# A change to a kernel

A Trainium2 kernel in raw Bass. Each change is traced through the code before it is run; then its result is given, and at the end why.

## The inputs

The reference program's inputs, by name, type and shape:

~~~text
r_dense_features: float32 [2048, 128]
ids: int32 [2048, 26]
tbl_0: float32 [12500, 128]
tbl_1: float32 [125000, 128]
tbl_2: float32 [1000, 128]
tbl_3: float32 [12500, 128]
tbl_4: float32 [1000, 128]
tbl_5: float32 [12500, 128]
tbl_6: float32 [1000, 128]
tbl_7: float32 [1000, 128]
tbl_8: float32 [1000, 128]
tbl_9: float32 [1250, 128]
tbl_10: float32 [1000, 128]
tbl_11: float32 [1250, 128]
tbl_12: float32 [12500, 128]
tbl_13: float32 [1250, 128]
tbl_14: float32 [1000, 128]
tbl_15: float32 [12500, 128]
tbl_16: float32 [1000, 128]
tbl_17: float32 [1250, 128]
tbl_18: float32 [1000, 128]
tbl_19: float32 [12500, 128]
tbl_20: float32 [12500, 128]
tbl_21: float32 [1000, 128]
tbl_22: float32 [12500, 128]
tbl_23: float32 [12500, 128]
tbl_24: float32 [1000, 128]
tbl_25: float32 [1000, 128]
W_top1: float32 [607, 512]
b_top1: float32 [512]
W_top2: float32 [512, 256]
b_top2: float32 [256]
W_top3: float32 [256, 1]
~~~

## The kernel

This version passes the check below. Lines that stand in the diff are not repeated here, as marked.

~~~python
from contextlib import ExitStack
import numpy as np
import concourse.bass as bass
from concourse import mybir
ALU = mybir.AluOpType
ACT = mybir.ActivationFunctionType
F32 = mybir.dt.float32
F32R = mybir.dt.float32r
I32 = mybir.dt.int32
P = 128
FEATURES = 26
VECTORS = FEATURES + 1
SLOT = 32
QUAD = P // SLOT
GROUPS = 4
JJ = -(-VECTORS // GROUPS)
SUBS = 2
TILE = SUBS * P
BATCHES = 4
# ... lines 20 to 47 stand in the diff
def build_dlrm_tower(nc, ids, looked_ids, dense, tables, small_tables, w1_pairs, w1_dense, b1, w2, b2, w3, eye,
                     row_numbers, out):
    tiles = dense.shape[0] // TILE
    ctx = ExitStack()
    with ctx:
        def sb(name, shape, dt):
            return ctx.enter_context(nc.sbuf_tensor(name, shape, dt))
        def psum(name, shape):
            return ctx.enter_context(nc.psum_tensor(name, shape, F32))
        def sem(name):
# ... lines 58 to 63 stand in the diff
        w2_hi = sb("w2_hi", [P, M1, UPPER2], F32R)
        w2_lo = sb("w2_lo", [P, M1, UPPER2], F32R)
        w3_sb = sb("w3_sb", [P, M2], F32)
        b1_sb = sb("b1_sb", [P, M1], F32)
        b2_sb = sb("b2_sb", [P, M2], F32)
        eye_sb = sb("eye_sb", [P, P], F32)
        rown_sb = sb("rown_sb", [P, CHUNKS], F32)
        table_hi = sb("table_hi", [P, NL, CHUNKS, P], F32R)
# ... lines 72 to 78 stand in the diff
        x_lo = sb("x_lo", [P, TILE], F32R)
        pairs_hi = sb("pairs_hi", [P, JJ, TILE], F32R)
        pairs_lo = sb("pairs_lo", [P, JJ, TILE], F32R)
        r1_hi = sb("r1_hi", [P, M1, TILE], F32R)
        r1_lo = sb("r1_lo", [P, M1, TILE], F32R)
        work = sb("work", [P, SUBS * JJ * P + (M1 + M2 + 1) * TILE], F32)
        at = SUBS * JJ * P
        pairs = [work[:, u * JJ * P:(u + 1) * JJ * P].rearrange("p (k s) -> p k s", k=JJ)
                 for u in range(SUBS)]
        r1 = work[:, at:at + M1 * TILE].rearrange("p (m s) -> p m s", m=M1)
        r2 = work[:, at + M1 * TILE:at + (M1 + M2) * TILE].rearrange("p (m s) -> p m s", m=M2)
# ... lines 90 to 111 stand in the diff
        rows_in = [sem(f"rows_in{u}") for u in range(SUBS)]
        rows_used = [sem(f"rows_used{u}") for u in range(SUBS)]
        gathering = sem("gathering")
        spread_in = sem("spread_in")
        onehot_made = sem("onehot_made")
        onehot_used = sem("onehot_used")
        turned = [sem(f"turned{b}") for b in range(2)]
        vectors_out = [sem(f"vectors_out{b}") for b in range(2)]
        x_hi_out = sem("x_hi_out")
        products = [sem(f"products{b}") for b in range(2)]
        act_moved = sem("act_moved")
        dve_moved = sem("dve_moved")
        pairs_hi_out = sem("pairs_hi_out")
        pairs_split = sem("pairs_split")
        layer = [sem(f"layer{b}") for b in range(2)]
        layer_read = [sem(f"layer_read{b}") for b in range(2)]
        r1_split = sem("r1_split")
        stored = sem("stored")
        y_sent = sem("y_sent")
# ... lines 131 to 168 stand in the diff
                for u in range(SUBS):
                    pool.wait_ge(idx_in[u], t * 16 + 16)
                    pool.wait_ge(rows_used[u], t + FREE)
                    pool.sem_inc(gathering, 1)
                    for n, f in enumerate(GATHERED):
                        nc.gpsimd.indirect_dma_start(
                            rows[u][:, n, :], None, tables[f],
                            bass.IndirectOffsetOnAxis(ap=idx[u][:, f:f + 1], axis=0),
                        ).then_inc(rows_in[u], 16)
# ... lines 178 to 185 stand in the diff
                    bank_free(t, b)
                to = ps_v[bank_of(b)][:, (l % 2) * TILE:(l % 2 + 1) * TILE]
# ... lines 188 to 223 stand in the diff
                for n, (stationary, moving) in enumerate(terms):
                    last = nc.tensor.matmul(ps_h[bank][0:m, 0:TILE], stationary, moving,
                                            start=n == 0, stop=n == len(terms) - 1)
                last.then_inc(layer[bank], 1)
            def three(w_hi, w_lo, a_hi, a_lo):
# ... lines 229 to 235 stand in the diff
                    terms += three(w1_hi[:, k, c], w1_lo[:, k, c], pairs_hi[:, k, :], pairs_lo[:, k, :])
                tower_step(t, m, terms)
            def layer2(t, m):
                if m == 0:
                    pe.wait_ge(r1_split, t * M1 + M1)
                c = slice(m * P, m * P + P)
                terms = []
                for k in range(M1):
                    terms += three(w2_hi[:, k, c], w2_lo[:, k, c], r1_hi[:, k, :], r1_lo[:, k, :])
                tower_step(t, M1 + m, terms)
            def layer3(t):
# ... lines 247 to 275 stand in the diff
                layer2(tiles - 1, m)
# ... lines 277 to 286 stand in the diff
        def share(u, k, s, g):
            n = len(range(g, VECTORS, GROUPS))
            frm = ps_g[k % 2][SLOT * s:SLOT * s + SLOT, :, s * VECTORS + g:(s + 1) * VECTORS:GROUPS]
            first = k * BQ * QUAD + s
            to = pairs[u][SLOT * g:SLOT * g + SLOT, 0:n, first:first + (BQ - 1) * QUAD + 1:QUAD]
            return to, frm.rearrange("p q j -> p j q")
        @block.scalar
# ... lines 294 to 308 stand in the diff
                act.wait_ge(products[k % 2], t * (SUBS * 2) + (u * 2 + k // 2 + 1))
                for s in ACT_SAMPLES:
# ... lines 311 to 320 stand in the diff
                frm = ps_h[bank][:, 0:TILE]
                if step < M1:
                    bias = b1_sb[:, step:step + 1]
                    nc.scalar.activation(r1[:, step, :], frm, ACT.Relu, bias=bias)
                    last = nc.scalar.activation(r1_hi[:, step, :], frm, ACT.Relu, bias=bias)
                elif step < M1 + M2:
                    m = step - M1
                    last = nc.scalar.activation(r2[:, m, :], frm, ACT.Relu, bias=b2_sb[:, m:m + 1])
                else:
# ... lines 330 to 418 stand in the diff
                    nc.vector.tensor_copy(to, frm).then_inc(vectors_out[1], 1)
            def dense_out(t, u):
                dve.wait_ge(x_hi_out, t * SUBS + (u + 1))
                nc.vector.tensor_tensor(x_lo[:, u * P:(u + 1) * P], vectors[:, u * P:(u + 1) * P, VECTORS - 1],
                                        x_hi[:, u * P:(u + 1) * P].bitcast(F32), ALU.subtract)
            def move(t, u, k):
                dve.wait_ge(products[k % 2], t * (SUBS * 2) + (u * 2 + k // 2 + 1))
                for s in DVE_SAMPLES:
# ... lines 427 to 436 stand in the diff
                nc.vector.tensor_tensor(r1_lo[:, m, :], r1[:, m, :], r1_hi[:, m, :].bitcast(F32),
# ... lines 438 to 507 stand in the diff
    row = {}
    at = P + FEATURES
    for i in range(FEATURES):
        row[i, FEATURES] = P + i
        for j in range(i + 1, FEATURES):
            row[i, j] = at
            at += 1
    where = np.full((JJ, GROUPS, SLOT), -1)
    for j in range(VECTORS):
        for i in range(j):
            where[j // GROUPS, j % GROUPS, i] = row[min(ORDER[i], ORDER[j]), max(ORDER[i], ORDER[j])]
    return where.reshape(JJ, P)
def kernel(**inputs):
    import concourse.bacc as bacc
    from concourse.bass_utils import run_bass_kernel_spmd
    a = {k: np.asarray(v) for k, v in inputs.items()}
    where = pair_rows()
    w1 = a["W_top1"]
    w1_pairs = np.zeros((JJ, P, UPPER1), w1.dtype)
    w1_pairs[where >= 0] = w1[where[where >= 0]]
    small = np.zeros((NL, CHUNKS * P, P), np.float32)
    for l, f in enumerate(LOOKED_UP):
        small[l, :len(a[f"tbl_{f}"])] = a[f"tbl_{f}"]
    data = {
        "ids": a["ids"],
        "looked_ids": np.ascontiguousarray(a["ids"][:, LOOKED_UP].T),
        "dense": a["r_dense_features"],
        "small_tables": np.ascontiguousarray(small.reshape(NL, CHUNKS, P, P).transpose(2, 0, 1, 3)),
        "w1_pairs": np.ascontiguousarray(w1_pairs.transpose(1, 0, 2)),
        "w1_dense": np.stack([w1[:P], w1[-P:]], axis=1),
        "b1": np.ascontiguousarray(a["b_top1"].reshape(M1, P).T),
        "w2": a["W_top2"],
        "b2": np.ascontiguousarray(a["b_top2"].reshape(M2, P).T),
        "w3": np.ascontiguousarray(a["W_top3"].reshape(M2, P).T),
        "eye": np.eye(P, dtype=np.float32),
        "row_numbers": np.arange(CHUNKS * P, dtype=np.float32).reshape(CHUNKS, P).T.copy(),
    }
    for f in GATHERED:
        data[f"tbl_{f}"] = a[f"tbl_{f}"]
    nc = bacc.Bacc("TRN2", target_bir_lowering=False, num_devices=1)
    d = {k: nc.dram_tensor(f"in_{k}", v.shape, mybir.dt.from_np(v.dtype), kind="ExternalInput").ap()
         for k, v in data.items()}
    out = nc.dram_tensor("out_y", (a["ids"].shape[0], 1), F32, kind="ExternalOutput").ap()
    build_dlrm_tower(nc, d["ids"], d["looked_ids"], d["dense"], {f: d[f"tbl_{f}"] for f in GATHERED}, d["small_tables"],
                     d["w1_pairs"], d["w1_dense"], d["b1"], d["w2"], d["b2"], d["w3"], d["eye"],
                     d["row_numbers"], out)
    r = run_bass_kernel_spmd(nc, [{f"in_{k}": v for k, v in data.items()}], core_ids=[0])
    return r.results[0]["out_y"]
~~~

## The check

Each version is built for the chip and then run in the instruction-level simulator with its race detector on. The run must end, and the outputs must be finite and agree with the reference within bounds. A version can fail by a data race, a semaphore race, a deadlock, NaN or inf, wrong values, a read of memory that it has not written, or a refusal by the build. The simulator fills memory that was never written with NaN and refuses most reads of bytes that still belong to an earlier tile. The race detector takes semaphore waits and drains, with what follows from them, as order. Queue order serves between TensorE's matmuls and transposes, except in the row-tile case below; on another engine it does not order a compute instruction's write after an earlier compute instruction's read, whatever the distance. It also counts as data races, when nothing orders them, two engines on one PSUM bank and 32-partition quadrant, reads included; two matmuls from different row tiles of one tiling mode into one bank and quadrant; and two Pool instructions in which different Q7 cores both read or both write the same 16 partitions, the cores being counted from each operand's start partition. A wait on an engine's compute instruction covers its earlier compute instructions. Most reads of SBUF or PSUM bytes last written under another tensor's name are refused, padding included.

## Change 1, to the kernel above

~~~diff
--- before.py
+++ after.py
@@ -20,28 +20,35 @@
 BQ = P // QUAD // BATCHES
 UPPER1, UPPER2 = 512, 256
 M1, M2 = UPPER1 // P, UPPER2 // P
-LOOKED_UP = [2, 4, 6, 7, 8, 10]
+LOOKED_UP = [2, 4, 6, 7, 8]
 GATHERED = [f for f in range(FEATURES) if f not in LOOKED_UP]
 ORDER = LOOKED_UP + GATHERED + [FEATURES]
 NL, NG = len(LOOKED_UP), len(GATHERED)
 CHUNKS = 8
 HALVES = 2
 HC = CHUNKS // HALVES
-LB = NL // 2
+RING = 2
+LB = -(-NL // 2)
 GB = -(-(NG + 1) // 4)
 BLOCKS = LB + SUBS * GB
+TURNED_AFTER_STEP = [[0, 1], [2, 3], [4, 5]]
+TURNED_AFTER_BATCH = [[], [], [], [0, 1, 2, 3, 4, 5]]
 ACT_SAMPLES, DVE_SAMPLES = (0, 1, 2), (3,)
 FREE = 1
 BANKS = 2
 def gathered_block(u, g):
-    return g if u == 0 else GB + LB + g
+    return LB + u * GB + g
 def looked_up_block(l):
-    return GB + l // 2
+    return l // 2
+def ends_block(l):
+    return l % 2 == 1 or l == NL - 1
 LAST_OF_ROWS = [gathered_block(u, GB - 1) for u in range(SUBS)]
 def bank_of(block):
     return block % 2
 def blocks_in(bank, blocks=BLOCKS):
     return (blocks - bank + 1) // 2
+def bank_uses(t, block):
+    return t * blocks_in(bank_of(block)) + blocks_in(bank_of(block), block)
 def gathered_vectors(g):
     return range(4 * g, min(4 * g + 4, NG + 1))
 STEPS = M1 + M2 + 1
@@ -58,6 +65,8 @@
             return ctx.enter_context(nc.semaphore(name))
         w1_hi = sb("w1_hi", [P, JJ, UPPER1], F32R)
         w1_lo = sb("w1_lo", [P, JJ, UPPER1], F32R)
+        wd_raw = sb("wd_raw", [P, 2, UPPER1], F32)
+        w2_raw = sb("w2_raw", [P, M1, UPPER2], F32)
         wd_sum = sb("wd_sum", [P, UPPER1], F32)
         wd_hi = sb("wd_hi", [P, UPPER1], F32R)
         wd_lo = sb("wd_lo", [P, UPPER1], F32R)
@@ -72,7 +81,7 @@
         table_lo = sb("table_lo", [P, NL, CHUNKS, P], F32R)
         idx = [sb(f"idx{u}", [P, FEATURES], I32) for u in range(SUBS)]
         spread = sb("spread", [P, NL, TILE], I32)
-        onehot = sb("onehot", [P, CHUNKS, TILE], F32R)
+        onehot = sb("onehot", [P, RING, CHUNKS, TILE], F32R)
         rows = [sb(f"rows{u}", [P, NG + 1, P], F32) for u in range(SUBS)]
         vectors = sb("vectors", [P, TILE, SLOT], F32)
         x_hi = sb("x_hi", [P, TILE], F32R)
@@ -90,22 +99,25 @@
         y = work[0:1, at + (M1 + M2) * TILE:at + (M1 + M2 + 1) * TILE]
         w1_raw = work[:, 0:JJ * UPPER1].rearrange("p (k n) -> p k n", k=JJ)
         stage = vectors[:].rearrange("p s v -> p (s v)")
-        table_raw = stage[:, 0:NL * CHUNKS * P].rearrange("p (f c d) -> p f c d", f=NL, c=CHUNKS)
-        at = NL * CHUNKS * P
-        wd_raw = stage[:, at:at + 2 * UPPER1].rearrange("p (c n) -> p c n", c=2)
-        w2_raw = stage[:, at + 2 * UPPER1:at + 2 * UPPER1 + M1 * UPPER2].rearrange("p (k n) -> p k n", k=M1)
+        one = CHUNKS * P
+        in_vectors = [stage[:, i * one:(i + 1) * one] for i in range(2)]
+        in_rows = [rows[1][:].rearrange("p v d -> p (v d)")[:, i * one:(i + 1) * one] for i in range(2)]
+        in_work = [work[:, i * one:(i + 1) * one] for i in range(NL - 4)]
+        table_raw = [x.rearrange("p (c d) -> p c d", c=CHUNKS) for x in in_vectors + in_rows + in_work]
         ps_v = [psum(f"ps_v{b}", [P, 512]) for b in range(2)]
         ps_g = [psum(f"ps_g{b}", [P, BQ, P]) for b in range(2)]
         ps_h = [psum(f"ps_h{b}", [P, 512]) for b in range(2)]
-        constants_in = sem("constants_in")
-        tables_in = sem("tables_in")
+        rown_in = sem("rown_in")
+        eye_in = sem("eye_in")
+        table_in = [sem(f"table_in{l}") for l in range(NL)]
         small_weights_in = sem("small_weights_in")
         w1_in = sem("w1_in")
         rounded = sem("rounded")
         summed = sem("summed")
-        tables_split = sem("tables_split")
+        table_split = sem("table_split")
+        work_free = sem("work_free")
         weights_split = sem("weights_split")
-        stage_read = sem("stage_read")
+        w1_split = sem("w1_split")
         pads_zeroed = sem("pads_zeroed")
         idx_in = [sem(f"idx_in{u}") for u in range(SUBS)]
         dense_in = [sem(f"dense_in{u}") for u in range(SUBS)]
@@ -131,38 +143,61 @@
         block = ctx.enter_context(nc.Block())
         @block.sync
         def _(sp):
-            def load_spread(t):
-                sp.dma_start(spread[:], looked_ids[:, bass.ds(t * TILE, TILE)].partition_broadcast(P)
-                             ).then_inc(spread_in, 16)
-            def load_idx(t, u):
-                sp.dma_start(idx[u][:], ids[bass.ds(t * TILE + u * P, P), :]).then_inc(idx_in[u], 16)
-            def load_dense(t, u):
-                sp.dma_start(rows[u][:, NG, :], dense[bass.ds(t * TILE + u * P, P), :]
-                             ).then_inc(dense_in[u], 16)
-            def store(t):
+            def samples(x, n, ahead, u=0, count=TILE):
+                return x[ahead * TILE + u * P:, :][bass.ds(n * TILE, count), :]
+            def load_spread(n, ahead):
+                sp.dma_start(spread[:], looked_ids[:, ahead * TILE:][:, bass.ds(n * TILE, TILE)]
+                             .partition_broadcast(P)).then_inc(spread_in, 16)
+            def load_idx(n, ahead, u):
+                sp.dma_start(idx[u][:], samples(ids, n, ahead, u, P)).then_inc(idx_in[u], 16)
+            def load_dense(n, ahead, u):
+                sp.dma_start(rows[u][:, NG, :], samples(dense, n, ahead, u, P)).then_inc(dense_in[u], 16)
+            def store(n, ahead):
                 bank = (STEPS - 1) % 2
-                sp.wait_ge(layer_read[bank], t * blocks_in(bank, STEPS) + (blocks_in(bank, STEPS) + FREE))
-                sp.dma_start(out[bass.ds(t * TILE, TILE), :].rearrange("b o -> o b"), y).then_inc(stored, 16)
-                sp.wait_ge(stored, t * 16 + 16)
+                sp.wait_ge(layer_read[bank], n * blocks_in(bank, STEPS)
+                           + ((ahead + 1) * blocks_in(bank, STEPS) + FREE))
+                sp.dma_start(samples(out, n, ahead).rearrange("b o -> o b"), y).then_inc(stored, 16)
+                sp.wait_ge(stored, n * 16 + (ahead + 1) * 16)
                 sp.sem_inc(y_sent, 1)
             sp.sem_inc(y_sent, FREE)
-            for u in range(SUBS):
-                load_idx(0, u)
-            load_spread(0)
-            sp.dma_start(rown_sb[:], row_numbers).then_inc(constants_in, 16)
-            sp.dma_start(eye_sb[:], eye).then_inc(constants_in, 16)
-            for u in range(SUBS):
-                load_dense(0, u)
-            with sp.Fori(0, tiles - 1) as t:
-                sp.wait_ge(onehot_made, t * (NL * HALVES) + NL * HALVES)
-                load_spread(t + 1)
-                for u in range(SUBS):
-                    sp.wait_ge(rows_in[u], t * (16 * NG) + 16 * NG)
-                    load_idx(t + 1, u)
-                    sp.wait_ge(rows_used[u], t + (1 + FREE))
-                    load_dense(t + 1, u)
-                store(t)
-            store(tiles - 1)
+            load_idx(0, 0, 0)
+            load_spread(0, 0)
+            sp.dma_start(rown_sb[:], row_numbers).then_inc(rown_in, 16)
+            for l in range(NL):
+                sp.dma_start(table_raw[l], small_tables[:, l]).then_inc(table_in[l], 16)
+                if l == 1:
+                    load_idx(0, 0, 1)
+                    sp.dma_start(eye_sb[:], eye).then_inc(eye_in, 16)
+                if l == 3:
+                    sp.dma_start(wd_raw[:], w1_dense).then_inc(small_weights_in, 16)
+                    sp.dma_start(w2_raw[:], w2.rearrange("(k p) n -> p k n", p=P)).then_inc(small_weights_in, 16)
+            load_dense(0, 0, 0)
+            sp.wait_ge(rows_used[1], FREE)
+            load_dense(0, 0, 1)
+            sp.wait_ge(work_free, 1)
+            sp.dma_start(w1_raw, w1_pairs).then_inc(w1_in, 16)
+            def load_next(n, ahead, u):
+                sp.wait_ge(rows_in[u], n * (16 * NG) + ahead * (16 * NG))
+                load_idx(n, ahead, u)
+                sp.wait_ge(rows_used[u], n + (ahead + FREE))
+                load_dense(n, ahead, u)
+            def load_next_spread(n, ahead):
+                sp.wait_ge(onehot_made, n * (NL * HALVES) + ahead * (NL * HALVES))
+                load_spread(n, ahead)
+            load_next(0, 1, 0)
+            load_next_spread(0, 1)
+            load_next(0, 1, 1)
+            load_next(0, 2, 0)
+            load_next_spread(0, 2)
+            store(0, 0)
+            load_next(0, 2, 1)
+            with sp.Fori(0, tiles - 3) as t:
+                load_next(t, 3, 0)
+                load_next_spread(t, 3)
+                store(t, 1)
+                load_next(t, 3, 1)
+            store(0, tiles - 2)
+            store(0, tiles - 1)
         @block.gpsimd
         def _(pool):
             with pool.Fori(0, tiles) as t:
@@ -178,8 +213,7 @@
         @block.tensor
         def _(pe):
             def bank_free(t, b):
-                bank = bank_of(b)
-                pe.wait_ge(vectors_out[bank], t * blocks_in(bank) + (blocks_in(bank, b) + FREE))
+                pe.wait_ge(vectors_out[bank_of(b)], bank_uses(t, b) + FREE)
             def look_up(t, l):
                 b = looked_up_block(l)
                 if l % 2 == 0:
@@ -188,36 +222,37 @@
                 for c in range(CHUNKS):
                     if c % HC == 0:
                         pe.wait_ge(onehot_made, t * (NL * HALVES) + (l * HALVES + c // HC + 1))
-                    nc.tensor.matmul(to, table_hi[:, l, c, :], onehot[:, c, :], start=c == 0, stop=False)
-                    last = nc.tensor.matmul(to, table_lo[:, l, c, :], onehot[:, c, :],
+                    nc.tensor.matmul(to, table_hi[:, l, c, :], onehot[:, l % RING, c, :], start=c == 0, stop=False)
+                    last = nc.tensor.matmul(to, table_lo[:, l, c, :], onehot[:, l % RING, c, :],
                                             start=False, stop=c == CHUNKS - 1)
                     if c % HC == HC - 1:
-                        last.then_inc(turned[bank_of(b)] if l % 2 and c == CHUNKS - 1 else onehot_used, 1)
-            def turn(t, u):
-                pe.wait_ge(rows_in[u], t * (16 * NG) + 16 * NG)
-                pe.wait_ge(dense_in[u], t * 16 + 16)
-                for g in range(GB):
+                        last.then_inc(turned[bank_of(b)] if ends_block(l) and c == CHUNKS - 1 else onehot_used, 1)
+            def turn(t, u, some):
+                for g in some:
+                    if g == 0:
+                        pe.wait_ge(rows_in[u], t * (16 * NG) + 16 * NG)
+                        pe.wait_ge(dense_in[u], t * 16 + 16)
                     b = gathered_block(u, g)
                     bank_free(t, b)
                     for n, v in enumerate(gathered_vectors(g)):
                         last = nc.tensor.transpose(ps_v[bank_of(b)][:, n * P:(n + 1) * P],
                                                    rows[u][:, v, :], eye_sb[:])
                     last.then_inc(turned[bank_of(b)], 1)
-            def multiply_pairs(t, u):
-                ready = gathered_block(1, 0) if u == 0 else BLOCKS
+            def vectors_ready(t, u):
+                ready = gathered_block(u + 1, 0)
                 for bank in range(2):
                     pe.wait_ge(vectors_out[bank], t * blocks_in(bank) + (blocks_in(bank, ready) + FREE))
-                for k in range(BATCHES):
-                    before = t * (SUBS * BATCHES) + (u * BATCHES + k - 1 + BANKS)
-                    pe.wait_ge(act_moved, before)
-                    pe.wait_ge(dve_moved, before)
-                    for q in range(BQ):
-                        s = u * P + (k * BQ + q) * QUAD
-                        last = nc.tensor.matmul(
-                            ps_g[k % 2][:, q, 0:QUAD * VECTORS],
-                            vectors[:, s:s + QUAD, :].rearrange("p s v -> p (s v)"),
-                            vectors[:, s:s + QUAD, 0:VECTORS], start=True, stop=True)
-                    last.then_inc(products[k % 2], 1)
+            def multiply_pairs(t, u, k):
+                before = t * (SUBS * BATCHES) + (u * BATCHES + k - 1 + BANKS)
+                pe.wait_ge(act_moved, before)
+                pe.wait_ge(dve_moved, before)
+                for q in range(BQ):
+                    s = u * P + (k * BQ + q) * QUAD
+                    last = nc.tensor.matmul(
+                        ps_g[k % 2][:, q, 0:QUAD * VECTORS],
+                        vectors[:, s:s + QUAD, :].rearrange("p s v -> p (s v)"),
+                        vectors[:, s:s + QUAD, 0:VECTORS], start=True, stop=True)
+                last.then_inc(products[k % 2], 1)
             def tower_step(t, step, terms, m=P):
                 bank = step % 2
                 pe.wait_ge(layer_read[bank], t * blocks_in(bank, STEPS) + (step // 2 + FREE))
@@ -229,7 +264,7 @@
                 return [(w_hi, a_hi), (w_lo, a_hi), (w_hi, a_lo)]
             def layer1(t, m):
                 if m == 0:
-                    pe.wait_ge(pairs_split, t * SUBS + SUBS)
+                    pe.wait_ge(pairs_split, t * (SUBS * 2) + SUBS * 2)
                 c = slice(m * P, m * P + P)
                 terms = three(wd_hi[:, c], wd_lo[:, c], x_hi[:], x_lo[:])
                 for k in range(JJ):
@@ -247,29 +282,43 @@
                 for step in range(M1, M1 + M2):
                     pe.wait_ge(layer_read[step % 2], t * blocks_in(step % 2, STEPS) + (step // 2 + 1 + FREE))
                 tower_step(t, M1 + M2, [(w3_sb[:, m:m + 1], r2[:, m, :]) for m in range(M2)], m=1)
-            pe.wait_ge(constants_in, 16 * 2)
+            for l in range(NL):
+                pe.wait_ge(table_split, l + 1)
+                look_up(0, l)
+            pe.wait_ge(eye_in, 16)
+            turn(0, 0, range(GB))
             pe.wait_ge(pads_zeroed, 1)
-            turn(0, 0)
-            pe.wait_ge(tables_split, 1)
-            for l in range(NL):
-                look_up(0, l)
-            multiply_pairs(0, 0)
-            turn(0, 1)
-            multiply_pairs(0, 1)
+            vectors_ready(0, 0)
+            for k in range(BATCHES):
+                multiply_pairs(0, 0, k)
+            turn(0, 1, range(GB))
             pe.wait_ge(weights_split, 1)
             with pe.Fori(0, tiles - 1) as t:
-                turn(t + 1, 0)
-                for m in range(M1):
-                    layer1(t, m)
-                    look_up(t + 1, m)
+                vectors_ready(t, 1)
+                for k in range(BATCHES):
+                    multiply_pairs(t, 1, k)
+                look_up(t + 1, 0)
+                look_up(t + 1, 1)
+                layer1(t, 0)
+                look_up(t + 1, 2)
+                layer1(t, 1)
+                look_up(t + 1, 3)
+                layer1(t, 2)
+                layer1(t, 3)
+                look_up(t + 1, 4)
                 layer2(t, 0)
-                look_up(t + 1, 4)
+                turn(t + 1, 0, TURNED_AFTER_STEP[0])
                 layer2(t, 1)
-                look_up(t + 1, 5)
+                turn(t + 1, 0, TURNED_AFTER_STEP[1])
                 layer3(t)
-                turn(t + 1, 1)
-                multiply_pairs(t + 1, 0)
-                multiply_pairs(t + 1, 1)
+                turn(t + 1, 0, TURNED_AFTER_STEP[2])
+                vectors_ready(t + 1, 0)
+                for k in range(BATCHES):
+                    multiply_pairs(t + 1, 0, k)
+                    turn(t + 1, 1, TURNED_AFTER_BATCH[k])
+            vectors_ready(tiles - 1, 1)
+            for k in range(BATCHES):
+                multiply_pairs(tiles - 1, 1, k)
             for m in range(M1):
                 layer1(tiles - 1, m)
             for m in range(M2):
@@ -277,10 +326,11 @@
             layer3(tiles - 1)
         def block_places(b):
             bank = ps_v[bank_of(b)]
-            if GB <= b < GB + LB:
-                return (bank[:].rearrange("p (v s) -> p v s", v=2),
-                        vectors[:, :, 2 * (b - GB):2 * (b - GB) + 2].rearrange("p s v -> p v s"))
-            u, g = (0, b) if b < GB else (1, b - GB - LB)
+            if b < LB:
+                n = min(2, NL - 2 * b)
+                return (bank[:, 0:n * TILE].rearrange("p (v s) -> p v s", v=n),
+                        vectors[:, :, 2 * b:2 * b + n].rearrange("p s v -> p v s"))
+            u, g = divmod(b - LB, GB)
             n, first = len(gathered_vectors(g)), NL + 4 * g
             return (bank[:, 0:n * P].rearrange("p (v s) -> p v s", v=n),
                     vectors[:, u * P:(u + 1) * P, first:first + n].rearrange("p s v -> p v s"))
@@ -294,15 +344,14 @@
         def _(act):
             def block_out(t, b):
                 if bank_of(b) == 0:
-                    act.wait_ge(turned[0], t * blocks_in(0) + (blocks_in(0, b) + 1))
+                    act.wait_ge(turned[0], bank_uses(t, b) + 1)
                     if b in LAST_OF_ROWS:
                         act.sem_inc(rows_used[LAST_OF_ROWS.index(b)], 1)
                     frm, to = block_places(b)
                     nc.scalar.copy(to, frm).then_inc(vectors_out[0], 1)
             def dense_out(t, u):
                 b = gathered_block(u, GB - 1)
-                bank = bank_of(b)
-                act.wait_ge(vectors_out[bank], t * blocks_in(bank) + (blocks_in(bank, b) + 1 + FREE))
+                act.wait_ge(vectors_out[bank_of(b)], bank_uses(t, b) + (1 + FREE))
                 nc.scalar.copy(x_hi[:, u * P:(u + 1) * P], vectors[:, u * P:(u + 1) * P, VECTORS - 1]
                                ).then_inc(x_hi_out, 1)
             def move(t, u, k):
@@ -311,10 +360,12 @@
                     for g in range(GROUPS):
                         last = nc.scalar.copy(*share(u, k, s, g))
                 last.then_inc(act_moved, 1)
-            def round_pairs(t, u):
-                act.wait_ge(act_moved, t * (SUBS * BATCHES) + ((u + 1) * BATCHES + BANKS))
-                act.wait_ge(dve_moved, t * (SUBS * BATCHES) + ((u + 1) * BATCHES + BANKS))
-                nc.scalar.copy(pairs_hi[:, :, u * P:(u + 1) * P], pairs[u]).then_inc(pairs_hi_out, 1)
+            def round_pairs(t, u, h):
+                moved = u * BATCHES + (h + 1) * BATCHES // 2 + BANKS
+                act.wait_ge(act_moved, t * (SUBS * BATCHES) + moved)
+                act.wait_ge(dve_moved, t * (SUBS * BATCHES) + moved)
+                a, b = h * P // 2, (h + 1) * P // 2
+                nc.scalar.copy(pairs_hi[:, :, u * P + a:u * P + b], pairs[u][:, :, a:b]).then_inc(pairs_hi_out, 1)
             def layer_out(t, step):
                 bank = step % 2
                 act.wait_ge(layer[bank], t * blocks_in(bank, STEPS) + (step // 2 + 1))
@@ -330,89 +381,87 @@
                     act.wait_ge(y_sent, t + FREE)
                     last = nc.scalar.copy(y, ps_h[bank][0:1, 0:TILE])
                 last.then_inc(layer_read[bank], 1)
-            for u in range(SUBS):
-                act.sem_inc(rows_used[u], FREE)
+            act.sem_inc(rows_used[0], FREE)
             act.sem_inc(vectors_out[0], FREE)
             act.sem_inc(act_moved, BANKS)
             for bank in range(2):
                 act.sem_inc(layer_read[bank], FREE)
-            act.dma_start(table_raw, small_tables).then_inc(tables_in, 16)
-            act.dma_start(wd_raw, w1_dense).then_inc(small_weights_in, 16)
-            act.dma_start(w2_raw, w2.rearrange("(k p) n -> p k n", p=P)).then_inc(small_weights_in, 16)
             act.dma_start(w3_sb[:], w3).then_inc(small_weights_in, 16)
             act.dma_start(b1_sb[:], b1).then_inc(small_weights_in, 16)
             act.dma_start(b2_sb[:], b2).then_inc(small_weights_in, 16)
-            act.dma_start(w1_raw, w1_pairs).then_inc(w1_in, 16)
-            act.wait_ge(tables_in, 16)
             for l in range(NL):
-                nc.scalar.copy(table_hi[:, l], table_raw[:, l]).then_inc(rounded, 1)
+                act.wait_ge(table_in[l], 16)
+                nc.scalar.copy(table_hi[:, l], table_raw[l]).then_inc(rounded, 1)
+                if l == 1:
+                    act.wait_ge(table_split, 2)
+                if l == 3:
+                    block_out(0, looked_up_block(0))
             act.wait_ge(small_weights_in, 16 * 5)
-            nc.scalar.copy(w2_hi[:], w2_raw).then_inc(rounded, 1)
-            act.wait_ge(summed, 1)
-            nc.scalar.copy(wd_hi[:], wd_sum[:]).then_inc(rounded, 1)
+            nc.scalar.copy(w2_hi[:], w2_raw[:]).then_inc(rounded, 1)
+            block_out(0, looked_up_block(4))
             act.wait_ge(w1_in, 16)
             nc.scalar.copy(w1_hi[:], w1_raw).then_inc(rounded, 1)
-            act.wait_ge(stage_read, 1)
-            act.wait_ge(pads_zeroed, 1)
             for b in range(GB):
                 block_out(0, b)
             dense_out(0, 0)
-            for b in range(GB, GB + LB):
-                block_out(0, b)
+            act.wait_ge(summed, 1)
+            nc.scalar.copy(wd_hi[:], wd_sum[:]).then_inc(rounded, 1)
             act.wait_ge(pads_zeroed, 2)
             for k in range(BATCHES):
                 move(0, 0, k)
-            round_pairs(0, 0)
-            for b in range(GB + LB, BLOCKS):
-                block_out(0, b)
+                if k % 2:
+                    round_pairs(0, 0, k // 2)
+            for g in range(GB):
+                block_out(0, gathered_block(1, g))
             dense_out(0, 1)
-            for k in range(BATCHES):
-                move(0, 1, k)
             with act.Fori(0, tiles - 1) as t:
-                round_pairs(t, 1)
-                for b in range(GB):
-                    block_out(t + 1, b)
-                for step in range(M1):
-                    layer_out(t, step)
-                    if step % 2:
-                        block_out(t + 1, looked_up_block(step))
+                for k in range(BATCHES):
+                    move(t, 1, k)
+                    if k % 2:
+                        round_pairs(t, 1, k // 2)
+                block_out(t + 1, looked_up_block(1))
+                for m in range(M1):
+                    layer_out(t, m)
+                block_out(t + 1, looked_up_block(4))
+                for n in range(3):
+                    layer_out(t, M1 + n)
+                    for g in TURNED_AFTER_STEP[n]:
+                        block_out(t + 1, gathered_block(0, g))
                 dense_out(t + 1, 0)
-                layer_out(t, M1)
-                layer_out(t, M1 + 1)
-                block_out(t + 1, looked_up_block(5))
-                layer_out(t, M1 + M2)
-                for b in range(GB + LB, BLOCKS):
-                    block_out(t + 1, b)
-                dense_out(t + 1, 1)
                 for k in range(BATCHES):
                     move(t + 1, 0, k)
-                round_pairs(t + 1, 0)
-                for k in range(BATCHES):
-                    move(t + 1, 1, k)
-            round_pairs(tiles - 1, 1)
+                    if k % 2:
+                        round_pairs(t + 1, 0, k // 2)
+                    for g in TURNED_AFTER_BATCH[k]:
+                        block_out(t + 1, gathered_block(1, g))
+                dense_out(t + 1, 1)
+            for k in range(BATCHES):
+                move(tiles - 1, 1, k)
+                if k % 2:
+                    round_pairs(tiles - 1, 1, k // 2)
             for step in range(STEPS):
                 layer_out(tiles - 1, step)
         @block.vector
         def _(dve):
             def half_used(t, l, h):
-                if l % 2 and h == HALVES - 1:
+                if ends_block(l) and h == HALVES - 1:
                     b = looked_up_block(l)
-                    dve.wait_ge(turned[bank_of(b)], t * blocks_in(bank_of(b)) + (blocks_in(bank_of(b), b) + 1))
+                    dve.wait_ge(turned[bank_of(b)], bank_uses(t, b) + 1)
                 else:
                     dve.wait_ge(onehot_used, t * (NL * HALVES - LB) + (l * HALVES - l // 2 + h + 1))
-            def make_onehot(t, l, first=False):
-                for h in range(HALVES):
-                    if l:
-                        half_used(t, l - 1, h)
+            def make_onehot(t, l, halves=range(HALVES), first=False):
+                for h in halves:
+                    if l >= RING:
+                        half_used(t, l - RING, h)
                     elif not first:
-                        half_used(t - 1, NL - 1, h)
+                        half_used(t - 1, max(i for i in range(NL) if i % RING == l), h)
                     for c in range(h * HC, (h + 1) * HC):
-                        last = nc.vector.tensor_scalar(onehot[:, c, :], spread[:, l, :], rown_sb[:, c:c + 1],
+                        last = nc.vector.tensor_scalar(onehot[:, l % RING, c, :], spread[:, l, :], rown_sb[:, c:c + 1],
                                                        None, ALU.is_equal)
                     last.then_inc(onehot_made, 1)
             def block_out(t, b):
                 if bank_of(b) == 1:
-                    dve.wait_ge(turned[1], t * blocks_in(1) + (blocks_in(1, b) + 1))
+                    dve.wait_ge(turned[1], bank_uses(t, b) + 1)
                     if b in LAST_OF_ROWS:
                         dve.sem_inc(rows_used[LAST_OF_ROWS.index(b)], 1)
                     frm, to = block_places(b)
@@ -427,10 +476,11 @@
                     for g in range(GROUPS):
                         last = nc.vector.tensor_copy(*share(u, k, s, g))
                 last.then_inc(dve_moved, 1)
-            def split_pairs(t, u):
-                dve.wait_ge(pairs_hi_out, t * SUBS + (u + 1))
-                nc.vector.tensor_tensor(pairs_lo[:, :, u * P:(u + 1) * P], pairs[u],
-                                        pairs_hi[:, :, u * P:(u + 1) * P].bitcast(F32), ALU.subtract
+            def split_pairs(t, u, h):
+                dve.wait_ge(pairs_hi_out, t * (SUBS * 2) + (u * 2 + h + 1))
+                a, b = h * P // 2, (h + 1) * P // 2
+                nc.vector.tensor_tensor(pairs_lo[:, :, u * P + a:u * P + b], pairs[u][:, :, a:b],
+                                        pairs_hi[:, :, u * P + a:u * P + b].bitcast(F32), ALU.subtract
                                         ).then_inc(pairs_split, 1)
             def split_r1(t, m):
                 dve.wait_ge(layer_read[m % 2], t * blocks_in(m % 2, STEPS) + (m // 2 + 1 + FREE))
@@ -438,70 +488,83 @@
                                         ALU.subtract).then_inc(r1_split, 1)
             dve.sem_inc(vectors_out[1], FREE)
             dve.sem_inc(dve_moved, BANKS)
-            dve.wait_ge(tables_in, 16)
-            for l in range(NL):
-                dve.wait_ge(rounded, l + 1)
-                last = nc.vector.tensor_tensor(table_lo[:, l], table_raw[:, l], table_hi[:, l].bitcast(F32), ALU.subtract)
-            last.then_inc(tables_split, 1)
+            def split_table(l, done):
+                dve.wait_ge(rounded, done)
+                nc.vector.tensor_tensor(table_lo[:, l], table_raw[l], table_hi[:, l].bitcast(F32),
+                                        ALU.subtract).then_inc(table_split, 1)
+            dve.wait_ge(rown_in, 16)
+            dve.wait_ge(spread_in, 16)
+            make_onehot(0, 0, first=True)
+            split_table(0, 1)
+            split_table(1, 2)
+            make_onehot(0, 1, first=True)
+            split_table(2, 3)
+            make_onehot(0, 2)
+            split_table(3, 4)
+            dve.wait_ge(table_split, 4)
+            dve.sem_inc(rows_used[1], FREE)
+            make_onehot(0, 3)
+            split_table(4, 5)
+            dve.wait_ge(table_split, 5)
+            dve.sem_inc(work_free, 1)
+            make_onehot(0, 4)
+            block_out(0, looked_up_block(3))
+            for g in range(GB):
+                block_out(0, gathered_block(0, g))
+                if g == 1:
+                    nc.vector.memset(vectors[:, :, VECTORS:SLOT], 0.0).then_inc(pads_zeroed, 1)
             dve.wait_ge(small_weights_in, 16 * 5)
             nc.vector.tensor_tensor(wd_sum[:], wd_raw[:, 0, :], wd_raw[:, 1, :], ALU.add).then_inc(summed, 1)
-            dve.wait_ge(rounded, NL + 1)
-            nc.vector.tensor_tensor(w2_lo[:], w2_raw, w2_hi[:].bitcast(F32), ALU.subtract).then_inc(stage_read, 1)
-            dve.wait_ge(stage_read, 1)
-            nc.vector.memset(vectors[:, :, VECTORS:SLOT], 0.0).then_inc(pads_zeroed, 1)
-            dve.wait_ge(constants_in, 16 * 2)
-            dve.wait_ge(spread_in, 16)
-            make_onehot(0, 0, first=True)
             dve.wait_ge(rounded, NL + 2)
-            nc.vector.tensor_tensor(wd_lo[:], wd_sum[:], wd_hi[:].bitcast(F32), ALU.subtract)
-            dve.wait_ge(rounded, NL + 3)
-            nc.vector.tensor_tensor(w1_lo[:], w1_raw, w1_hi[:].bitcast(F32), ALU.subtract).then_inc(weights_split, 1)
-            dve.wait_ge(weights_split, 1)
+            nc.vector.tensor_tensor(w1_lo[:], w1_raw, w1_hi[:].bitcast(F32), ALU.subtract).then_inc(w1_split, 1)
+            dve.wait_ge(w1_split, 1)
             for u in range(SUBS):
                 last = nc.vector.memset(pairs[u][SLOT * (GROUPS - 1):P, JJ - 1, :], 0.0)
             last.then_inc(pads_zeroed, 1)
-            for b in range(GB):
-                block_out(0, b)
-            for l in range(1, NL):
-                make_onehot(0, l)
-                if l == 1:
-                    dense_out(0, 0)
-                if l % 2 == 0:
-                    block_out(0, looked_up_block(l - 1))
-            block_out(0, looked_up_block(NL - 1))
+            dense_out(0, 0)
             for k in range(BATCHES):
                 move(0, 0, k)
-            split_pairs(0, 0)
-            for b in range(GB + LB, BLOCKS):
-                block_out(0, b)
+                if k % 2:
+                    split_pairs(0, 0, k // 2)
+            nc.vector.tensor_tensor(w2_lo[:], w2_raw[:], w2_hi[:].bitcast(F32), ALU.subtract)
+            dve.wait_ge(rounded, NL + 3)
+            nc.vector.tensor_tensor(wd_lo[:], wd_sum[:], wd_hi[:].bitcast(F32), ALU.subtract).then_inc(weights_split, 1)
+            for g in range(GB):
+                block_out(0, gathered_block(1, g))
             dense_out(0, 1)
-            for k in range(BATCHES):
-                move(0, 1, k)
             with dve.Fori(0, tiles - 1) as t:
-                block_out(t + 1, 1)
-                split_pairs(t, 1)
-                for b in range(2, GB):
-                    block_out(t + 1, b)
                 dve.wait_ge(spread_in, t * 16 + 32)
-                make_onehot(t + 1, 0)
-                for m in range(M1):
-                    if m < M1 - 1:
-                        split_r1(t, m)
-                        make_onehot(t + 1, m + 1)
-                split_r1(t, M1 - 1)
-                dense_out(t + 1, 0)
+                for k in range(BATCHES):
+                    move(t, 1, k)
+                    if k == 2:
+                        split_pairs(t, 1, 0)
+                    if k < 3:
+                        make_onehot(t + 1, k // HALVES, [k % HALVES])
+                split_pairs(t, 1, 1)
+                make_onehot(t + 1, 1, [1])
+                make_onehot(t + 1, 2)
+                split_r1(t, 0)
+                make_onehot(t + 1, 3)
+                split_r1(t, 1)
                 block_out(t + 1, looked_up_block(3))
                 make_onehot(t + 1, 4)
-                make_onehot(t + 1, 5)
-                for b in range(GB + LB, BLOCKS):
-                    block_out(t + 1, b)
-                dense_out(t + 1, 1)
+                split_r1(t, 2)
+                split_r1(t, 3)
+                for g in sum(TURNED_AFTER_STEP, []):
+                    block_out(t + 1, gathered_block(0, g))
+                dense_out(t + 1, 0)
                 for k in range(BATCHES):
                     move(t + 1, 0, k)
-                split_pairs(t + 1, 0)
-                for k in range(BATCHES):
-                    move(t + 1, 1, k)
-            split_pairs(tiles - 1, 1)
+                    if k == 2:
+                        split_pairs(t + 1, 0, 0)
+                    for g in TURNED_AFTER_BATCH[k]:
+                        block_out(t + 1, gathered_block(1, g))
+                split_pairs(t + 1, 0, 1)
+                dense_out(t + 1, 1)
+            for k in range(BATCHES):
+                move(tiles - 1, 1, k)
+                if k % 2:
+                    split_pairs(tiles - 1, 1, k // 2)
             for m in range(M1):
                 split_r1(tiles - 1, m)
 def pair_rows():
~~~

### Trace

1. Hunks in order.
- Constants: feature 10 becomes gathered, RING=2, lookup blocks are numbered first, and `ends_block` and `bank_uses` are added.
- SBUF: separate `wd_raw` and `w2_raw`, `onehot` gets a ring axis, and raw tables move into `vectors`, `rows[1]` and `work`.
- Semaphores: `rown_in`, `eye_in`, `table_in[l]`, `table_split`, `work_free`, `w1_split`.
- Sync: loads run up to three tiles ahead, and stores are renumbered.
- Tensor: lookups come first, turns and batches are split up, and `vectors_ready` is added.
- `block_places` follows the new numbering.
- Scalar: startup, half-tile rounding and a new loop order.
- Vector: startup, ring, half-tile splits and a new loop order.

2. Numbers: NL=5, NG=21, GB=6, LB=3, BLOCKS=15. Lookup blocks are 0, 1, 2. Gathered blocks are 3..8 for u=0 and 9..14 for u=1. Even blocks use `ps_v[0]` (8 per tile) and odd blocks `ps_v[1]` (7 per tile). `bank_uses(0, b)` for b=0, 2, 4, 6, 8 gives 0, 1, 2, 3, 4, which matches increasing block order.

3. Does SBUF still fit? In bytes per partition: w1 28672; raw weights 8192; wd 6144; w2 8192; small constants 576; tables 40960; idx 208; spread 5120; onehot 16384; rows 22528; vectors 32768; x 2048; pairs 14336; r1 split 8192; work 14336. The total is 208656. The Trainium skill's SBUF page leaves 224 minus 16 KiB, about 208 KiB, so about 4,200 remain. It fits, with small-tensor padding well inside that.

4. Are the raw tables overwritten early? Tables 0 and 1 fill samples 0..63 of `vectors`. ACT's first write there follows `act.wait_ge(table_split, 2)`, and DVE's follows its wait for 5. Tables 2 and 3 take 2048 of the 2816 floats of `rows[1]`, which is released by `rows_used[1]` after `table_split` 4. Table 4 lies in `work[:, 0:1024]`, and the w1 load waits for `work_free` after split 5. The padding memset and the moves follow `w1_split`. These hold.

5. Is the one-hot ring counted properly with odd NL? Ends are l=1, 3, 4, so `onehot_used` rises 10-3=7 per tile. Entry (4,0) is 8-2+1=7. Slot 0 at the next tile waits on l=4 and slot 1 on l=3, by the `max(...)`. DVE makes halves in the order 0.0, 0.1, 1.0, 1.1, 2.0 onward, as PE counts them. This closes.

6. Sync indices: spread and idx loads cover tiles 0, 1, 2, then t+3 up to tiles-1. Stores cover 0, then t+1 up to tiles-3, then the last two. `rounded` reaches 5 for the tables, 6 for w2, 7 for w1 and 8 for wd. DVE waits for 7 and 8 in that order. The small weights add to 80 over two queues, and only the full sum is awaited. The numbers agree.

7. ACT startup against block numbers. Table copies 0..3 run, then `block_out(0, looked_up_block(0))` handles block 0. After table 4 and w2, `block_out(0, looked_up_block(4))` handles block 2. `vectors_out[0]` is then 1+1+1=3. After `w1_hi` comes the retained text:
`for b in range(GB): block_out(0, b)`
followed by `dense_out(0, 0)`. Under the old numbering 0..5 were the gathered blocks of u=0. Now they are 3..8. Could the helper translate? It takes b as given: `if bank_of(b) == 0:`, `bank_uses(t, b) + 1`, `block_places(b)`. The loop therefore evacuates blocks 0, 2, 4, and blocks 6 and 8 never. DVE's counterpart uses `gathered_block(0, g)`, so the two sides disagree.

8. What orders the second evacuation of block 0? It waits for `turned[0]` >= 1, met long before. It reads all 512 columns of `ps_v[0]`. PE, after the lookups, runs `turn(0, 0, range(GB))`. Block 4 waits for `vectors_out[0]` >= 2+1=3, which the genuine block 2 evacuation already supplied. Its four transposes then write `ps_v[0]`. Nothing makes them wait for the extra read, and the extra read does not wait for `turned[0]` = 3. ACT has been held on `w1_in`, so PE may well be writing at that point. The repeated block 2 waits only for 2 and has the same problem.

9. The Trainium skill's PSUM page says a TensorE write and a ScalarE read of one bank and quadrant must be kept apart, and that the hardware does not arbitrate. Here even the same columns are touched. The accesses are unordered whatever the timing, so this is a data race on `ps_v[0]`. Block 6 adds another: its wait for 4 can be met by the duplicate of block 0, while the duplicate of block 2 has yet to read.

10. Later consequences. The five real and spurious evacuations plus the initial 1 bring `vectors_out[0]` to 6, so `vectors_ready(0, 0)` passes its threshold of blocks_in(0,9)+1=6. Block 6 holds vectors 17..20 and block 8 holds 25..26, both unwritten for u=0. `dense_out(0, 0)` reads vector 26 in samples 0..127, and samples 64..127 there never had even staging data. That is an unwritten read. `rows_used[0]` also misses its block 8 increment, so SP waits for 2 and tile 1 stalls. Both come after the duplicate reads in ACT's order.

11. Other startup order: block 1 on DVE gives `vectors_out[1]`=2, block 3 needs 2, and so on. u=1's blocks use `gathered_block(1, g)` on both engines, and the loop bodies use translated numbers. Nothing earlier than step 8 fails: table splitting and the lookups reach block 2 without a cycle.

12. The forecast ranks the `ps_v[0]` conflict between ACT's repeated block 0 or 2 copy and PE's block 4 transposes first, since it is unordered on every schedule and met before the unwritten vectors and the lost `rows_used[0]` increment. A data race is expected, with an unwritten read as the nearest alternative.

Verdict before the run: it fails with a data race (chance of passing: 3 in 100).

### Result

The version read memory that it had not written, or went out of bounds.

~~~text
RuntimeError: Attempt to read data for sbuf tensor vectors (id: 28) accessed memory that's partially uninitialized
~~~

## Trying a fix

Steps 7 and 10 found this fault: ACT's startup loop passes 0 to 5 where `gathered_block(0, g)` is due. The message's tensor `vectors` (id 28) is the one step 10 leaves partly unwritten. Translating the index there suffices; the other printed callers already translate.

~~~diff
--- before.py
+++ after.py
@@ -402,6 +402,6 @@
             act.wait_ge(w1_in, 16)
             nc.scalar.copy(w1_hi[:], w1_raw).then_inc(rounded, 1)
-            for b in range(GB):
-                block_out(0, b)
+            for g in range(GB):
+                block_out(0, gathered_block(0, g))
             dense_out(0, 0)
             act.wait_ge(summed, 1)
~~~

ACT now evacuates blocks 4, 6 and 8 once each, bringing `vectors_out[0]` from 3 to 6, releasing `rows_used[0]`, and filling vector 26 before `dense_out(0, 0)`. This also removes the spurious bank reads. No space or semaphore is added. A pass is expected; the remaining risk is a second fault in the new loop order or half-tile splits, hidden because the run ended during startup. The printed counts close there. Chance of passing: 88 in 100.

The patched version passed the check.

The run confirms that translating the index removes the unwritten read and that the renumbered startup and loop order pass the check; it was not run on a chip. The patch cures the fault: each bank-0 gathered block of `u=0` is copied once, no wait is added, and nothing of the change is given up. It does not show separately that the `ps_v[0]` conflict or the lost `rows_used[0]` increment would have been reported.

## Why change 1 failed

The deciding rule is the checker's, shown by the message: an engine's copy may not read memory never written. A satisfied count proves only that increments were given, not that the right blocks were copied. Before the change, `gathered_block(0, g)` returned `g`, so the raw index in the scalar startup loop named the right block. Vector 26, which `dense_out(0, 0)` reads, then lay in block 5, an odd block, and the vector engine's startup loop over the same numbers copied it. Now it lies in block 8, an even block, which only the scalar engine copies.

On a chip (not run) stale values would be used. The code also lets repeated copies of blocks 0 and 2 meet PE writes in `ps_v[0]`, which the Trainium skill's PSUM page calls a collision. The missing `rows_used[0]` increment would stall SP.

The trace in hindsight. Steps 7 and 10 reached the cause and the unwritten read; step 12 ranked them wrongly. It put the `ps_v[0]` conflict first because it was "unordered on every schedule", without checking that the other fault is equally certain. The printed counts settle that: the wait for 6 in `dense_out(0, 0)` is met by exactly the six increments, and no instruction writes vector 26 in samples 64 to 127 before that read. Where nothing has ever written the bytes, as in samples 64 to 127 here, such a read fails under any timing. Being earlier in ACT's order did not decide which report appeared; the message gives the unwritten read.

Step 10 also calls blocks 6 and 8 "both unwritten for u=0". Samples 0 to 63 hold raw table bytes, as its own later sentence implies, so only samples 64 to 127 are unwritten. The space sum of 208656 recounts correctly. The conflict of steps 8 and 9 follows from the code, but no run shows it. The patched version has neither it nor the lost `rows_used[0]` increment.

To carry over. When a change renumbers blocks, check every retained loop that passes a raw index to the helpers, and compare which blocks each engine really copies, not only how many increments it gives. Where such a loop skips a block, find the first read of that block's bytes and ask who ever wrote them.
